# A change to a kernel

A Trainium2 kernel in raw Bass. Each change is traced through the code before it is run; then its result is given, and at the end why.

## The inputs

From the reference program:

~~~python
kernel_name = 'mk_prb_d2_jaxref_r8_184e05'
~~~

The reference program's inputs, by name, type and shape:

~~~text
L0_attn_h_t: float32 [8, 1024, 128]
L0_attn_W_DQ: float32 [128, 32]
L0_attn_b_DQ: float32 [32]
L0_attn_W_UQ: float32 [32, 1024]
L0_attn_b_UQ: float32 [1024]
L0_attn_W_DKV: float32 [128, 32]
L0_attn_b_DKV: float32 [32]
L0_attn_W_UK: float32 [32, 1024]
L0_attn_b_UK: float32 [1024]
L0_attn_W_UV: float32 [32, 1024]
L0_attn_b_UV: float32 [1024]
L0_attn_W_QR: float32 [32, 256]
L0_attn_b_QR: float32 [256]
L0_attn_W_KR: float32 [128, 32]
L0_attn_b_KR: float32 [32]
L0_attn_W_O: float32 [1024, 128]
L0_attn_b_O: float32 [128]
L0_ffn_router_w: float32 [8, 128]
L0_ffn_w_gate: float32 [8, 256, 128]
L0_ffn_w_up: float32 [8, 256, 128]
L0_ffn_w_down: float32 [8, 128, 256]
L1_attn_qkv_w: float32 [384, 128]
L1_attn_qkv_b: float32 [384]
L1_attn_proj_w: float32 [128, 128]
L1_attn_proj_b: float32 [128]
L1_ffn_router_weight: float32 [8, 128]
L1_ffn_router_bias: float32 [8]
L1_ffn_gate_up_proj: float32 [8, 512, 128]
L1_ffn_gate_up_proj_bias: float32 [8, 512]
L1_ffn_down_proj: float32 [8, 128, 256]
L1_ffn_down_proj_bias: float32 [8, 128]
~~~

## The kernel

This version passes the check below. Parts that the changes do not touch are left out, as marked.

~~~python
from contextlib import ExitStack
import numpy as np
import concourse.bass as bass
from concourse import mybir
F32 = mybir.dt.float32
F32R = mybir.dt.float32r
ALU = mybir.AluOpType
ACT = mybir.ActivationFunctionType
X = mybir.AxisListType.X
P = 128
BATCH = 8
SEQ = 1024
NT = SEQ // P
D = 128
BANK = 512
HALVES = SEQ // BANK
LN_EPS = 1e-5
H0, DK, DC, DR = 8, 128, 32, 32
KD = DC + DR
SCALE = 1.0 / float(np.sqrt(DK + DR))
QUAD = P // DC
QUADS = H0 // QUAD
GROUPS = QUADS * NT
TILES = GROUPS * QUAD
STEPS = H0 + TILES
T_LAG = 2
INV_LAG = 1
VALUES_LAG = 3
SCALES_LAG = 7
SCALED_LAG = 8
OUTPUT_LAG = 9
ADDED_LAG = 10
ROUTER_STEP = 8
ROUTER_EXP_STEPS = (18, 20)
GATES_STEP = QUAD + NT * QUAD + 3
UNIT_STEP = STEPS + T_LAG
NORM_STATS = 8
NORM_VAR = 13
NORM_APPLY = 17
NEXT_TRANSPOSE = 14
H1, D1 = 16, 8
EPS1 = 1e-6
E, F = 8, 256
FH = F // P
UNITS = E * FH * HALVES
JITTER2 = 0.02
TOP_K = 4
ALPHA, LIMIT = 1.702, 7.0
MINUS_INF = -3.0e38
EARLY_UNITS = 4
FLOW_SIGMOID = 0
FLOW_SUMS = 4
FLOW_WEIGHTS = (3, 4, 5, 6, 7, 8)
FLOW_BIAS = 22
FLOW_SUMS2 = 11
FLOW_CONSERVED = (10, 11, 12, 13)
FLOW_ALLOC = 14
FLOW_VALUES = 15
FLOW_KV = 19
FLOW_OUT = 22
FLOW_HEADS = 25
FLOW_PROJ = 28
DOWN_LAG = 4
DVE_STEPS = 50
DVE_STEPS_BEFORE = 2
POOL_STEPS = 2 * E + UNITS // 2
def step_of(t):
    return t + (t // (NT * QUAD) + 1) * QUAD
def use_of(w):
    quad, s = divmod(w, QUAD + NT * QUAD)
    if not 0 <= w < STEPS:
        return None, None
    return (quad * QUAD + s, None) if s < QUAD else (None, quad * NT * QUAD + s - QUAD)
def group_at(w, lag):
    t = use_of(w - lag)[1]
    return t // QUAD if t is not None and t % QUAD == QUAD - 1 else None
class Signal:
    def __init__(self, sem, per, start):
        self.sem, self.per, self.start = sem, per, start
    def at(self, b, k):
        return k if b is None else b.times(self.per) + (self.start + k)
class Sequence:
    def __init__(self, engine, index):
        self.engine, self.index, self.products = engine, index, {}
    def times(self, n):
        if n not in self.products:
            self.products[n] = self.engine.snap(self.index * n)
        return self.products[n]
def two_layer_kernel(nc, ins, out):
    with ExitStack() as ctx:
        def sb(name, shape, dt=F32):
            return ctx.enter_context(nc.sbuf_tensor(name, shape, dt))
        def signal(name, per=0, start=0):
            return Signal(ctx.enter_context(nc.semaphore(name)), per, start)
        x_in = sb("x_in", [P, NT, D])
        x_mid = sb("x_mid", [P, NT, D])
        xT = [sb(f"xT{l}", [P, SEQ]) for l in range(2)]
        stats = sb("stats", [P, NT, 6])
        mean_var = sb("mean_var", [P, NT, 2])
# ... lines 100 to 102 left out
        minus_half = sb("minus_half", [P, NT])
        keys = sb("keys", [P, SEQ], F32R)
        q_parts = sb("q_parts", [P, QUAD, 2, SEQ], F32R)
        probs = sb("probs", [P, 3, SEQ])
        probsT = sb("probsT", [P, 2 * QUAD, SEQ])
        latent = sb("latent", [P, NT, DC])
        neg_max = sb("neg_max", [P, 4])
        row_sum = sb("row_sum", [P, 2, QUAD])
        inv_sum = sb("inv_sum", [P, 2, QUAD])
        out_room = sb("out_room", [P, 2, 2, P])
        scale_sb, o_latent = out_room[:, 0, :, :], out_room[:, 1, :, :]
        x_high, x_low = q_parts[:, 0, 0, :], q_parts[:, 0, 1, :]
        w_split = q_parts[:, 1, :, :].rearrange("p a b -> p (a b)").rearrange("p (s h c) -> p s h c", s=4, h=2)
        room = probsT[:, :, :].rearrange("p a b -> p (a b)")
        qkv = room[:, 0:NT * 3 * D].rearrange("p (n c) -> p n c", n=NT)
        weighted = room[:, 3 * SEQ:5 * SEQ].rearrange("p (n c) -> p n c", n=NT)
        tmp = room[:, 5 * SEQ:6 * SEQ].rearrange("p (n c) -> p n c", n=NT)
        v_comp = room[:, 6 * SEQ:7 * SEQ].rearrange("p (n c) -> p n c", n=NT)
        q_normT = room[:, 7 * SEQ:8 * SEQ]
        heads_out, heads_outT = tmp, room[:, 6 * SEQ:7 * SEQ]
        flow_q, flow_k, flow_v = qkv[:, :, 0:D], qkv[:, :, D:2 * D], qkv[:, :, 2 * D:3 * D]
        def heads(x):
            return x.rearrange("p n (h d) -> p n h d", d=D1)
        def per_head(x):
            return x.rearrange("p (n h) -> p n h", n=NT).unsqueeze(3).to_broadcast([P, NT, H1, D1])
        sums_eps = latent[:, :, :].rearrange("p n c -> p (n c)")
        inv_flow = sb("inv_flow", [P, 2, NT * H1])
        conserved = weighted[:, 0:2, D:2 * D]
        sink_alloc = weighted[:, 2, D:2 * D]
        source_exp = weighted[:, 3, D:2 * D]
        kv = weighted[:, 4, D:2 * D]
        source_inv = sb("source_inv", [P, H1])
        logits = sb("logits", [P, NT, E])
        gate_w = sb("gate_w", [P, NT, E])
        r_a, r_b, r_c, r_d, r_e = (sb(f"r_{c}", [P, NT, E]) for c in "abcde")
        rank = sb("rank", [P, NT, E])
        top1, top2, r_s1, r_s2 = (sb(f"top_{c}", [P, NT]) for c in "abcd")
        r_exp = sb("r_exp", [P, 2, NT, E])
        gate_wT = sb("gate_wT", [E, SEQ])
        gate_rows = sb("gate_rows", [P, E // 4, SEQ])
        gate_bc = sb("gate_bc", [P, 2, SEQ])
        ffn_t = sb("ffn_t", [P, 2, BANK])
        ffn_g3, ffn_u4 = sb("ffn_g3", [P, 3, BANK]), sb("ffn_u4", [P, 4, BANK])
        ffn_g = [ffn_g3[:, i, :] for i in range(3)] + [out_room[:, :, :, :].rearrange("p a b c -> p (a b c)")]
        ffn_u = [ffn_u4[:, i, :] for i in range(4)]
        ffn_h4 = sb("ffn_h4", [P, BANK])
        ffn_gu = sb("ffn_gu", [P, 2, BANK])
        pair_a, pair_b = (t[:, 0, :].rearrange("p (n e j) -> p n e j", n=NT, e=E) for t in (ffn_t, ffn_gu))
        y_T = probs[:, 0, :]
        ffn_h = [probs[:, slot, c * BANK:(c + 1) * BANK] for slot in (0, 2) for c in range(2)] + [ffn_h4[:, :]]
        x_norm = [probs[:, l + 1, :].rearrange("p (n d) -> p n d", d=D) for l in range(2)]
        ident = sb("ident", [P, P])
        ones_column = sb("ones", [P, 1])
        ones = ones_column[:, :].to_broadcast([P, P])
        same_head = sb("same_head", [P, H1, D1])
        earlier = sb("earlier", [P, E, E])
        w_q = sb("w_q", [P, H0, P])
        b_q = sb("b_q", [P, H0])
        w_k = sb("w_k", [P, P])
        b_k = sb("b_k", [P, 1])
        w_dkv = sb("w_dkv", [P, DC])
        b_dkv = sb("b_dkv", [P, DC])
        w_o = sb("w_o", [P, QUADS, D])
        b_o = sb("b_o", [P, D])
        w_gate_up = [sb(f"w_gate_up{l}", [P, E * FH, 2, P]) for l in range(2)]
        w_down = [sb(f"w_down{l}", [P, E * FH, D]) for l in range(2)]
        w_router = [sb(f"w_router{l}", [P, E]) for l in range(2)]
        b_router = sb("b_router", [P, E])
        b_gate = sb("b_gate", [P, E * FH])
        b_up = sb("b_up", [P, E * FH])
        b_down = sb("b_down", [E, D])
        w_qkv = sb("w_qkv", [P, 3 * D])
        b_qkv = sb("b_qkv", [P, 3 * D])
        w_proj = sb("w_proj", [P, D])
        b_proj = sb("b_proj", [P, D])
        take = [0]
        def prep(parts, *shape):
            n = int(np.prod(shape))
            v = room[0:parts, take[0]:take[0] + n]
            take[0] += n
            return v.rearrange("p (a b) -> p a b", a=shape[0]) if len(shape) > 1 else v
        uq_T = prep(P, H0, DC + 1)
        uk_T = prep(P, H0, DC)
        uv_T = prep(P, H0, DC)
        wo_heads = prep(P, H0, D)
        b_uv = prep(P, H0)
        dq_T = prep(DC, D)
        b_dq1 = prep(DC + 1, 1)
        q_rope = prep(DC + 1, H0, DR)
        absorbed = prep(DC + 1, H0, P)
        b_o_in = prep(P, D)
        ps = ctx.enter_context(nc.psum_tensor("ps", [P, 8, BANK], F32))
        def banks(a, n=2):
            return ps[:, a:a + n, :].rearrange("p a b -> p (a b)")
        weights_in = signal("weights_in")
        pool_consts = signal("pool_consts")
        prep_mm = signal("prep_mm")
        prep_sb = signal("prep_sb")
        prep_act = signal("prep_act")
        x_loaded = signal("x_loaded", 16, start=16)
        x_taken = signal("x_taken", 1)
        y_stored = signal("y_stored", 16, start=1)
        dve_step = signal("dve_step", DVE_STEPS, start=DVE_STEPS_BEFORE)
        pool_step = signal("pool_step", POOL_STEPS)
        pool_carrier = signal("pool_carrier")
        var_ready = signal("var_ready", 2, start=1)
        rstd_ready = signal("rstd_ready", 2, start=1)
        norm_ready = signal("norm_ready", 2 * NT, start=NT)
        normT_ready = signal("normT_ready", 4, start=2)
        xT_ready = signal("xT_ready", 4, start=2)
        k_proj = signal("k_proj", 1, start=1)
        keys_high = signal("keys_high", 1, start=1)
        keys_ready = signal("keys_ready", 1, start=1)
        latent_mm = signal("latent_mm", 1)
        latent_ready = signal("latent_ready", 1)
        q_proj = signal("q_proj", H0)
        q_high = signal("q_high", H0)
        q_ready = signal("q_ready", H0)
        scores_ready = signal("scores_ready", TILES)
        max_ready = signal("max_ready", TILES)
        exp_done = signal("exp_done", TILES)
        pT_low = signal("pT_low", TILES)
        pT_high = signal("pT_high", TILES)
        low_copied = signal("low_copied", TILES)
        high_copied = signal("high_copied", TILES)
        inv_ready = signal("inv_ready", GROUPS)
        u_ready = signal("u_ready", GROUPS)
        scale_ready = signal("scale_ready", GROUPS)
        u_scaled = signal("u_scaled", GROUPS)
        o_ready = signal("o_ready", GROUPS)
        o_added = signal("o_added", GROUPS)
        x_high_ready = signal("x_high_ready", 2)
        x_low_ready = signal("x_low_ready", 2)
        w_high_ready = signal("w_high_ready", 2 * E * FH)
        w_low_ready = signal("w_low_ready", 2 * E * FH)
        logits_mm = signal("logits_mm", 2)
        shift_ready = signal("shift_ready", 3)
        r_exp_done = signal("r_exp_done", 3)
        gate_ready = signal("gate_ready", 2)
        gateT_mm = signal("gateT_mm", 2)
        gateT_ready = signal("gateT_ready", 2)
        rows_ready = signal("rows_ready", 64)
        gu_ready = signal("gu_ready", 2 * UNITS)
        gate_lim = signal("gate_lim", UNITS)
        tanh_done = signal("tanh_done", 2 * UNITS)
        gate_copied = signal("gate_copied", UNITS)
        up_copied = signal("up_copied", UNITS)
        g_free = signal("g_free", 2 * UNITS)
        gu_done = signal("gu_done", UNITS + UNITS // 2)
        h_ready = signal("h_ready", 2 * UNITS)
        down_done = signal("down_done", 2 * UNITS)
        yT_ready = signal("yT_ready", 4)
        y_mm = signal("y_mm", 4)
        y_added = signal("y_added", 4, start=1)
        qkv_mm = signal("qkv_mm", NT)
        z_ready = signal("z_ready", NT)
        sig_tanh = signal("sig_tanh", 1)
        qk_ready = signal("qk_ready", 1)
        sums_mm = signal("sums_mm", 2)
        sums2_taken = signal("sums2_taken", 1)
        inv_flow_ready = signal("inv_flow_ready", 1)
        weighted_q = signal("weighted_q", 1)
        weighted_k = signal("weighted_k", 1)
        bias_added = signal("bias_added", 1)
        qnT_mm = signal("qnT_mm", 2)
        qnT_ready = signal("qnT_ready", 2)
        conserved_ready = signal("conserved_ready", 1)
        flow_act = signal("flow_act", 2)
        v_ready = signal("v_ready", 1)
        kv_mm = signal("kv_mm", 1)
        kv_ready = signal("kv_ready", 1)
        heads_mm = signal("heads_mm", 2)
# ... lines 275 to 277 left out
        proj_mm = signal("proj_mm", 2)
        proj_added = signal("proj_added", 2)
        loads = [
            (uq_T, "UQ_T"), (uk_T, "UK_T"), (uv_T, "UV_T"), (wo_heads, "W_O"), (b_uv, "b_UV"), (dq_T, "DQ_T"),
            (b_dq1, "b_DQ1"), (q_rope, "Q_rope"), (w_k[:, :], "W_K"), (b_k[:, :], "b_K"), (w_dkv[:, :], "W_DKV"),
            (w_gate_up[0][:, :, :, :], "gate_up0"), (w_down[0][:, :, :], "down0"),
            (w_router[0][:, :], "router0"), (w_qkv[:, :], "W_QKV"), (w_proj[:, :], "W_PROJ"),
            (w_gate_up[1][:, :, :, :], "gate_up1"), (w_down[1][:, :, :], "down1"),
            (w_router[1][:, :], "router1"), (b_gate[:, :], "b_gate"), (b_up[:, :], "b_up"), (b_down[:, :], "b_down"),
        ]
        rows = [(b_dkv, "b_DKV", DC), (b_o_in, "b_O", D), (b_qkv, "b_QKV", 3 * D), (b_proj, "b_PROJ", D),
                (b_router, "b_ROUTER", E)]
        ALL_WEIGHTS = 16 * (len(loads) + len(rows))
        block = ctx.enter_context(nc.Block())
        @block.sync
        def _(sp):
            for dst, name in loads:
                sp.dma_start(dst, ins[name]).then_inc(weights_in.sem, 16)
            for dst, name, n in rows:
                sp.dma_start(dst[:, 0:n], ins[name].partition_broadcast(P)).then_inc(weights_in.sem, 16)
            sp.dma_start(x_in[:, :, :], ins["x"][0, :, :].rearrange("(n p) d -> p n d", p=P)
                         ).then_inc(x_loaded.sem, 16)
            sp.sem_inc(y_stored.sem, 1)
            with sp.Fori(0, BATCH) as index:
                b = Sequence(sp, index)
                sp.wait_ge(x_taken.sem, x_taken.at(b, 1))
                sp.dma_start(x_in[:, :, :], ins["x"][bass.ds(sp.snap((index + 1) % BATCH), 1), :, :].rearrange("a (n p) d -> p (a n) d", p=P)
                             ).then_inc(x_loaded.sem, 16)
                for l in range(2):
                    sp.wait_ge(gateT_ready.sem, gateT_ready.at(b, l + 1))
                    for g in range(E // 4):
                        sp.dma_start(gate_rows[0:97:32, g, :], gate_wT[4 * g:4 * g + 4, :]).then_inc(rows_ready.sem, 16)
                sp.wait_ge(y_added.sem, y_added.at(b, 4))
                sp.dma_start(out[bass.ds(index, 1), :, :].rearrange("a (n p) d -> p (a n) d", p=P), x_mid[:, :, :]
                             ).then_inc(y_stored.sem, 16)
            sp.wait_ge(y_stored.sem, y_stored.per * BATCH + 1)
        @block.gpsimd
        def _(pool):
            nc.gpsimd.memset(minus_half[:, :], -0.5).then_inc(pool_consts.sem, 1)
            nc.gpsimd.memset(ident[:, :], 0.0).then_inc(pool_consts.sem, 1)
            nc.gpsimd.memset(ones_column[:, :], 1.0).then_inc(pool_consts.sem, 1)
            nc.gpsimd.memset(same_head[:, :, :], 1.0).then_inc(pool_consts.sem, 1)
            nc.gpsimd.memset(earlier[:, :, :], 1.0).then_inc(pool_consts.sem, 1)
            pool.wait_ge(pool_consts.sem, 5)
            nc.gpsimd.affine_select(out=ident[:, :], in_=ident[:, :], compare_op=ALU.not_equal, fill=1.0, base=0,
                                    pattern=[[-1, P]], channel_multiplier=1).then_inc(pool_consts.sem, 1)
            nc.gpsimd.affine_select(out=same_head[:, :, :], in_=same_head[:, :, :], compare_op=ALU.is_ge, fill=0.0,
                                    base=0, pattern=[[-D1, H1], [0, D1]], channel_multiplier=1
                                    ).then_inc(pool_consts.sem, 1)
            pool.wait_ge(pool_consts.sem, 7)
            nc.gpsimd.affine_select(out=same_head[:, :, :], in_=same_head[:, :, :], compare_op=ALU.is_ge, fill=0.0,
                                    base=D1 - 1, pattern=[[D1, H1], [0, D1]], channel_multiplier=-1
                                    ).then_inc(pool_consts.sem, 1)
            nc.gpsimd.affine_select(out=earlier[:, :, :], in_=earlier[:, :, :], compare_op=ALU.is_ge, fill=0.0,
                                    base=-1, pattern=[[1, E], [-1, E]], channel_multiplier=0
                                    ).then_inc(pool_consts.sem, 1)
            def inverse_deviation(b, k):
                pool.wait_ge(var_ready.sem, var_ready.at(b, k))
                nc.gpsimd.tensor_tensor(rstd[:, :], var_eps[:, :], minus_half[:, :], ALU.pow
                                        ).then_inc(rstd_ready.sem, 1)
            inverse_deviation(None, 1)
            with pool.Fori(0, BATCH) as index:
                b = Sequence(pool, index)
                steps = 0
                for l in range(2):
                    if l == 1:
                        inverse_deviation(b, 2)
                    for u in range(UNITS):
                        e, c = u // (FH * HALVES), u % HALVES
                        if u == 0 or (u % (FH * HALVES) == 2 and e + 1 < E):
                            to = 0 if u == 0 else e + 1
                            if u == 0:
                                pool.wait_ge(rows_ready.sem, rows_ready.at(b, 32 * (l + 1)))
                            else:
                                pool.wait_ge(h_ready.sem, h_ready.at(b, l * UNITS + u))
                            pool.sem_inc(pool_carrier.sem, 1)
                            nc.gpsimd.partition_broadcast(
                                gate_bc[:, to % 2, :], gate_rows[32 * (to % 4):32 * (to % 4) + 1, to // 4, :]
                            ).then_inc(pool_step.sem, 1)
                            steps += 1
                            pool.wait_ge(pool_step.sem, pool_step.at(b, steps))
                        if l == 1 and u % 2 == 1:
                            if u >= 3:
                                pool.wait_ge(h_ready.sem, h_ready.at(b, UNITS + u - 1))
                            pool.wait_ge(g_free.sem, g_free.at(b, UNITS + u + 1))
                            nc.gpsimd.tensor_tensor(ffn_gu[:, 1, :], ffn_g[u % 4], ffn_u[u % 4], ALU.mult
                                                    ).then_inc(pool_step.sem, 1)
                            steps += 1
                            pool.wait_ge(pool_step.sem, pool_step.at(b, steps))
                        else:
                            pool.wait_ge(gu_done.sem, gu_done.at(b, u + 1 if l == 0 else UNITS + u // 2 + 1))
                        if u >= 5:
                            pool.wait_ge(down_done.sem, down_done.at(b, l * UNITS + u - 4))
                        nc.gpsimd.tensor_tensor(ffn_h[u % 5], ffn_gu[:, u % 2, :],
                                                gate_bc[:, e % 2, c * BANK:(c + 1) * BANK], ALU.mult
                                                ).then_inc(h_ready.sem, 1)
                        if l == 0 and u == NORM_VAR + 1:
                            inverse_deviation(b, 1)
                        if l == 1 and u == FLOW_WEIGHTS[4]:
                            pool.wait_ge(inv_flow_ready.sem, inv_flow_ready.at(b, 1))
                            nc.gpsimd.tensor_tensor(heads(weighted[:, :, D:2 * D]), heads(flow_k),
                                                    per_head(inv_flow[:, 1, :]), ALU.mult).then_inc(weighted_k.sem, 1)
                        if l == 1 and u == FLOW_BIAS:
                            pool.wait_ge(norm_ready.sem, norm_ready.at(b, 2 * NT))
                            nc.gpsimd.tensor_tensor(x_mid[:, :, :], x_mid[:, :, :],
                                                    b_proj[:, :].unsqueeze(1).to_broadcast([P, NT, D]), ALU.add
                                                    ).then_inc(bias_added.sem, 1)
                        if l == 1 and u == FLOW_VALUES:
                            pool.wait_ge(flow_act.sem, flow_act.at(b, 2))
                            nc.gpsimd.tensor_tensor(heads(v_comp), heads(flow_v), per_head(source_exp), ALU.mult
                                                    ).then_inc(v_ready.sem, 1)
                assert steps == POOL_STEPS, steps
        @block.scalar
        def _(act):
            act.wait_ge(weights_in.sem, ALL_WEIGHTS)
            for l in range(2):
                nc.scalar.mul(w_down[l][:, :, :], w_down[l][:, :, :], 0.5).then_inc(prep_act.sem, 1)
            def copy_xT(b, l, before, bank):
                for c in range(2):
                    act.wait_ge(normT_ready.sem, normT_ready.at(b, before + c + 1))
                    nc.scalar.copy(xT[l][:, c * BANK:(c + 1) * BANK], ps[:, bank + c, :]).then_inc(xT_ready.sem, 1)
            def router_exp(b, k):
                act.wait_ge(shift_ready.sem, shift_ready.at(b, k + 1))
                src = r_c if k == 1 else r_a
                nc.scalar.activation(r_exp[:, k % 2, :, :], src[:, :, :], ACT.Exp).then_inc(r_exp_done.sem, 1)
            def copy_gatesT(b, l):
                act.wait_ge(gateT_mm.sem, gateT_mm.at(b, l + 1))
                nc.scalar.copy(gate_wT[:, :], banks(4)[0:E, :]).then_inc(gateT_ready.sem, 1)
            def experts_out(b, l):
                for c in range(HALVES):
                    act.wait_ge(down_done.sem, down_done.at(b, (l + 1) * UNITS))
                    nc.scalar.copy(y_T[:, c * BANK:(c + 1) * BANK], ps[:, 4 + c, :]).then_inc(yT_ready.sem, 1)
            def make_keys_high(b):
                act.wait_ge(k_proj.sem, k_proj.at(b, 1))
                nc.scalar.activation(probs[KD:P, 1, :].bitcast(F32R), banks(6)[KD:P, :], ACT.Identity,
                                     bias=b_k[KD:P, :])
                nc.scalar.activation(keys[0:KD, :], banks(6)[0:KD, :], ACT.Identity, bias=b_k[0:KD, :]
                                     ).then_inc(keys_high.sem, 1)
            copy_xT(None, 0, 0, 6)
            make_keys_high(None)
            with act.Fori(0, BATCH) as index:
                b = Sequence(act, index)
                def query_high(h):
                    act.wait_ge(q_proj.sem, q_proj.at(b, h + 1))
                    nc.scalar.activation(q_parts[:, h % QUAD, 0, :], banks(2 * (h % 2)), ACT.Identity,
                                         bias=b_q[:, h:h + 1]).then_inc(q_high.sem, 1)
                def split_high(l):
                    if l == 0:
                        act.wait_ge(scores_ready.sem, scores_ready.at(b, TILES - 2))
                    else:
                        act.wait_ge(xT_ready.sem, xT_ready.at(b, 2))
                    nc.scalar.copy(x_high, xT[l][:, :]).then_inc(x_high_ready.sem, 1)
                def split_weights_high(l, f):
                    if l == 1 or f >= 4:
                        act.wait_ge(gu_ready.sem, gu_ready.at(b, l * UNITS + (f - 3) * HALVES))
                    nc.scalar.copy(w_split[:, f % 4, 0, :], w_gate_up[l][:, f, :, :].rearrange("p a b -> p (a b)")
                                   ).then_inc(w_high_ready.sem, 1)
                def attention_step(w):
                    t = use_of(w - T_LAG)[1]
                    if t is not None:
                        act.wait_ge(pT_low.sem, pT_low.at(b, t + 1))
                        if t >= 2 * QUAD:
                            act.wait_ge(u_ready.sem, u_ready.at(b, t // QUAD - 1))
                        nc.scalar.copy(probsT[:, t % (2 * QUAD), 0:BANK], ps[:, 4, :]).then_inc(low_copied.sem, 1)
                    h, t = use_of(w)
                    if h is not None:
                        query_high(h)
                    if t is not None:
# ... lines 446 to 448 left out
                        g = t // QUAD
                        if g >= 2 and t % QUAD == 0:
                            act.wait_ge(inv_ready.sem, inv_ready.at(b, g - 1))
                        nc.scalar.activation(probs[:, t % 3, :], banks(2 * (t % 2)), ACT.Exp,
# ... lines 453 to 472 left out
                for u in range(UNITS):
                    if u % HALVES == 0 and u // HALVES + 2 < E * FH:
                        split_weights_high(0, u // HALVES + 2)
                    act.wait_ge(gu_ready.sem, gu_ready.at(b, u + 1))
                    if u >= 2:
# ... lines 478 to 488 left out
                def copies(u):
                    if u >= 4 and u % 2 == 0:
                        act.wait_ge(gu_done.sem, gu_done.at(b, UNITS + (u - 4) // 2 + 1))
                    elif u >= 4:
                        act.wait_ge(h_ready.sem, h_ready.at(b, UNITS + u - 3))
                    act.wait_ge(gu_ready.sem, gu_ready.at(b, UNITS + u + 1))
                    f = u // HALVES
                    nc.scalar.activation(ffn_g[u % 4], ps[:, u % 2, :], ACT.Identity,
                                         bias=b_gate[:, f:f + 1]).then_inc(gate_copied.sem, 1)
                    nc.scalar.activation(ffn_u[u % 4], ps[:, 2 + u % 2, :], ACT.Identity,
                                         bias=b_up[:, f:f + 1]).then_inc(up_copied.sem, 1)
# ... lines 500 to 505 left out
                for u in range(UNITS):
                    if u % HALVES == 0 and u // HALVES + 3 < E * FH:
                        split_weights_high(1, u // HALVES + 3)
                    if u >= EARLY_UNITS:
                        copies(u)
# ... lines 511 to 515 left out
                    if u in (FLOW_SUMS2, FLOW_SUMS2 + 1):
                        c = u - FLOW_SUMS2
                        act.wait_ge(qnT_mm.sem, qnT_mm.at(b, c + 1))
                        nc.scalar.copy(q_normT[:, c * BANK:(c + 1) * BANK], ps[:, 6, :]).then_inc(qnT_ready.sem, 1)
                    if u == FLOW_ALLOC:
                        act.wait_ge(conserved_ready.sem, conserved_ready.at(b, 1))
# ... lines 522 to 524 left out
                    if u == FLOW_HEADS - 1:
                        for c in range(2):
                            act.wait_ge(headsT_mm.sem, headsT_mm.at(b, c + 1))
                            nc.scalar.copy(heads_outT[:, c * BANK:(c + 1) * BANK], ps[:, 6 + c, :]
                                           ).then_inc(headsT_ready.sem, 1)
                    if u == NEXT_TRANSPOSE + 1:
# ... lines 531 to 534 left out
        def _(dve):
            dve.wait_ge(weights_in.sem, ALL_WEIGHTS)
            dve.wait_ge(prep_mm.sem, 1)
            for h in range(H0):
                for half in range(2):
                    nc.vector.tensor_scalar(absorbed[:, h, half * KD:half * KD + DC],
                                            ps[0:DC + 1, 0, h * DC:(h + 1) * DC], SCALE, None, ALU.mult)
                    last = nc.vector.tensor_scalar(absorbed[:, h, half * KD + DC:(half + 1) * KD], q_rope[:, h, :],
                                                   SCALE, None, ALU.mult)
                last.then_inc(prep_sb.sem, 1)
            dve.wait_ge(prep_mm.sem, 2)
# ... lines 546 to 553 left out
            def link(ins, aggregates_next=False):
                count[0] += 1
                ins.then_inc(dve_step.sem, 1)
                dve.wait_ge(dve_step.sem, dve_step.at(b, count[0]))
                if aggregates_next:
                    nc.vector.memset(spare[:, 0:1], 0.0)
            def norm_stats(x, tiles):
                for n in tiles:
                    last = nc.vector.bn_stats(stats[:, n, :], x[:, n, :])
                return last
            def norm_variance():
                for n in range(NT):
                    last = nc.vector.bn_aggr(mean_var[:, n, :], stats[:, n, :])
                link(last)
                nc.vector.tensor_scalar(var_eps[:, :], mean_var[:, :, 1], LN_EPS, None, ALU.add
                                        ).then_inc(var_ready.sem, 1)
            def norm_apply(l, x, tiles):
                for n in tiles:
                    nc.vector.tensor_scalar(x_norm[l][:, n, :], x[:, n, :], mean_var[:, n, 0:1], rstd[:, n:n + 1],
                                            ALU.subtract, ALU.mult).then_inc(norm_ready.sem, 1)
            def make_keys():
                dve.wait_ge(keys_high.sem, keys_high.at(b, 1))
                nc.vector.scalar_tensor_tensor(keys[KD:P, :], banks(6)[KD:P, :], b_k[KD:P, :], probs[KD:P, 1, :],
                                               ALU.add, ALU.subtract).then_inc(keys_ready.sem, 1)
# ... lines 578 to 585 left out
            with dve.Fori(0, BATCH) as index:
                b, count[0] = Sequence(dve, index), 0
                def wide(v):
                    return v.unsqueeze(2).to_broadcast([P, NT, E])
                def ranks():
# ... lines 591 to 595 left out
                    link(nc.vector.tensor_tensor(pair_b, pair_b,
                                                 earlier[:, :, :].unsqueeze(1).to_broadcast([P, NT, E, E]), ALU.mult))
                    yield
                    link(nc.vector.tensor_tensor(pair_a, pair_a, pair_b, ALU.add))
# ... lines 600 to 602 left out
                def route_two():
# ... lines 604 to 612 left out
                    yield from ranks()
                    link(nc.vector.tensor_scalar(r_b[:, :, :], rank[:, :, :], 0.0, MINUS_INF, ALU.is_equal, ALU.mult))
                    yield
                    link(nc.vector.tensor_tensor(r_b[:, :, :], r_b[:, :, :], logits[:, :, :], ALU.add))
# ... lines 617 to 622 left out
                    link(nc.vector.scalar_tensor_tensor(r_d[:, :, :], logits[:, :, :], -1.0, logits[:, :, :],
                                                        ALU.mult, ALU.max))
                    yield
                    for k, (top, total) in enumerate(((top1, r_s1), (top2, r_s2))):
# ... lines 627 to 630 left out
                        link(nc.vector.scalar_tensor_tensor(r_e[:, :, :], r_e[:, :, :], JITTER2, gate_w[:, :, :],
                                                            ALU.mult, ALU.add))
                        yield
                        dve.wait_ge(r_exp_done.sem, r_exp_done.at(b, k + 1))
                        link(nc.vector.scalar_tensor_tensor(r_e[:, :, :], r_e[:, :, :], 0.0, r_exp[:, k, :, :],
                                                            ALU.is_ge, ALU.mult))
                        yield
                        link(nc.vector.tensor_reduce(total[:, :], r_e[:, :, :], X, ALU.add))
# ... lines 639 to 641 left out
                    link(nc.vector.scalar_tensor_tensor(r_e[:, :, :], rank[:, :, :], 0.0, wide(r_s1[:, :]),
                                                        ALU.is_equal, ALU.mult))
                    yield
                    link(nc.vector.scalar_tensor_tensor(r_d[:, :, :], rank[:, :, :], 1.0, wide(r_s2[:, :]),
                                                        ALU.is_equal, ALU.mult))
                    yield
                    nc.vector.tensor_tensor(gate_w[:, :, :], r_e[:, :, :], r_d[:, :, :], ALU.add
                                            ).then_inc(gate_ready.sem, 1)
                    yield
                def route_four():
# ... lines 652 to 662 left out
                    link(nc.vector.scalar_tensor_tensor(r_e[:, :, :], rank[:, :, :], TOP_K - 0.5, r_exp[:, 0, :, :],
                                                        ALU.is_lt, ALU.mult))
                    yield
                    link(nc.vector.tensor_reduce(r_s1[:, :], r_e[:, :, :], X, ALU.add))
                    link(nc.vector.reciprocal(r_s1[:, :], r_s1[:, :]))
                    nc.vector.tensor_tensor(gate_w[:, :, :], r_e[:, :, :], wide(r_s1[:, :]), ALU.mult
                                            ).then_inc(gate_ready.sem, 1)
                    yield
                def experts_add(l):
                    for c in range(2):
                        dve.wait_ge(y_mm.sem, y_mm.at(b, 2 * l + c + 1))
                        nc.vector.tensor_tensor(
                            x_mid[:, 4 * c:4 * c + 4, :], x_mid[:, 4 * c:4 * c + 4, :],
                            ps[:, c, :].rearrange("p (n d) -> p n d", d=D), ALU.add).then_inc(y_added.sem, 1)
                route = route_two()
                def split_low(l):
                    dve.wait_ge(x_high_ready.sem, x_high_ready.at(b, l + 1))
                    nc.vector.tensor_tensor(x_low, xT[l][:, :], x_high.bitcast(F32), ALU.subtract
                                            ).then_inc(x_low_ready.sem, 1)
                def split_weights_low(l, f):
                    dve.wait_ge(w_high_ready.sem, w_high_ready.at(b, l * E * FH + f + 1))
                    nc.vector.tensor_tensor(w_split[:, f % 4, 1, :],
                                            w_gate_up[l][:, f, :, :].rearrange("p a b -> p (a b)"),
                                            w_split[:, f % 4, 0, :].bitcast(F32), ALU.subtract
                                            ).then_inc(w_low_ready.sem, 1)
                def attention_step(w):
# ... lines 689 to 703 left out
                    if t is not None:
                        dve.wait_ge(pT_high.sem, pT_high.at(b, t + 1))
                        if t >= 2 * QUAD:
                            dve.wait_ge(u_ready.sem, u_ready.at(b, t // QUAD - 1))
                        nc.vector.tensor_copy(probsT[:, t % (2 * QUAD), BANK:SEQ], ps[:, 5, :]
                                              ).then_inc(high_copied.sem, 1)
                    g = group_at(w, INV_LAG)
# ... lines 711 to 716 left out
                    if g is not None:
# ... lines 718 to 720 left out
                        nc.vector.tensor_tensor(o_latent[:, g % 2, :], ps[:, 6 + g % 2, 0:P],
                                                scale_sb[:, g % 2, :], ALU.mult).then_inc(u_scaled.sem, 1)
                    g = group_at(w, ADDED_LAG)
                    if g is not None:
# ... lines 725 to 753 left out
                for u in range(UNITS):
                    if u % HALVES == 1 and u // HALVES + 2 < E * FH:
                        split_weights_low(0, u // HALVES + 2)
                    dve.wait_ge(tanh_done.sem, tanh_done.at(b, u + 1))
                    nc.vector.scalar_tensor_tensor(ffn_g[u % 3], ffn_t[:, u % 2, :], 1.0, ps[:, u % 2, :],
                                                   ALU.add, ALU.mult).then_inc(g_free.sem, 1)
                    dve.wait_ge(g_free.sem, g_free.at(b, u + 1))
                    if u >= 2:
                        dve.wait_ge(h_ready.sem, h_ready.at(b, u - 1))
                    nc.vector.tensor_tensor(ffn_gu[:, u % 2, :], ffn_g[u % 3], ps[:, 2 + u % 2, :], ALU.mult
                                            ).then_inc(gu_done.sem, 1)
                    attention_step(UNIT_STEP + u)
# ... lines 766 to 800 left out
                def flow_products(x, total):
                    link(nc.vector.scalar_tensor_tensor(tmp, x, EPS1, total.unsqueeze(1).to_broadcast([P, NT, D]),
                                                        ALU.add, ALU.mult))
                def flow_sums(dst):
                    link(nc.vector.tensor_reduce(dst, tmp.rearrange("p n (h d) -> p (n h) d", d=D1), X, ALU.add))
                def flow_step(u):
                    if u == FLOW_SIGMOID:
                        dve.wait_ge(sig_tanh.sem, sig_tanh.at(b, 1))
                        nc.vector.tensor_scalar(qkv[:, :, 0:2 * D], qkv[:, :, 0:2 * D], 0.5, 0.5, ALU.mult, ALU.add
                                                ).then_inc(qk_ready.sem, 1)
                    if u == FLOW_WEIGHTS[0]:
# ... lines 812 to 823 left out
                    if u == FLOW_WEIGHTS[5]:
                        nc.vector.tensor_tensor(heads(weighted[:, :, 0:D]), heads(flow_q), per_head(inv_flow[:, 0, :]),
                                                ALU.mult).then_inc(weighted_q.sem, 1)
                    if u == FLOW_CONSERVED[0]:
                        dve.wait_ge(sums_mm.sem, sums_mm.at(b, 2))
# ... lines 829 to 841 left out
                    if u == FLOW_VALUES:
                        dve.wait_ge(flow_act.sem, flow_act.at(b, 1))
                        link(nc.vector.tensor_scalar(sink_alloc, sink_alloc, 0.5, 0.5, ALU.mult, ALU.add))
                    if u == FLOW_KV - 1:
                        dve.wait_ge(kv_mm.sem, kv_mm.at(b, 1))
                        link(nc.vector.tensor_reduce(
                            source_inv[:, :], ps[:, 7, 0:NT * H1].rearrange("p (n h) -> p h n", n=NT), X, ALU.add))
                        nc.vector.reciprocal(source_inv[:, :], source_inv[:, :])
                        link(nc.vector.scalar_tensor_tensor(kv, ps[:, 6, 0:D], float(SEQ),
                                                            same_head[:, :, :].rearrange("p h d -> p (h d)"),
                                                            ALU.mult, ALU.mult))
                        nc.vector.tensor_tensor(kv.rearrange("p (h d) -> p h d", d=D1),
                                                kv.rearrange("p (h d) -> p h d", d=D1),
                                                source_inv[:, :].unsqueeze(2).to_broadcast([P, H1, D1]), ALU.mult
                                                ).then_inc(kv_ready.sem, 1)
                    if u == FLOW_OUT - 1:
                        for c in range(2):
                            dve.wait_ge(heads_mm.sem, heads_mm.at(b, c + 1))
                            half = slice(4 * c, 4 * c + 4)
                            nc.vector.tensor_tensor(heads(heads_out[:, half, :]),
                                                    ps[:, 6 + c, :].rearrange("p (n h d) -> p n h d", n=4, d=D1),
                                                    per_head(sink_alloc)[:, half, :, :], ALU.mult
                                                    ).then_inc(heads_ready.sem, 1)
                    if u == FLOW_PROJ - 1:
# ... lines 866 to 872 left out
                for u in range(UNITS):
                    f = u // HALVES
                    if u % HALVES == 1 and f + 3 < E * FH:
                        split_weights_low(1, f + 3)
                    dve.wait_ge(gate_copied.sem, gate_copied.at(b, u + 1))
# ... lines 878 to 883 left out
                    nc.vector.scalar_tensor_tensor(ffn_g[u % 4], ffn_t[:, u % 2, :], 1.0, ffn_g[u % 4],
                                                   ALU.add, ALU.mult).then_inc(g_free.sem, 1)
                    if u % 2 == 0:
                        dve.wait_ge(g_free.sem, g_free.at(b, UNITS + u + 1))
                        if u >= 2:
                            dve.wait_ge(h_ready.sem, h_ready.at(b, UNITS + u - 1))
                        nc.vector.tensor_tensor(ffn_gu[:, 0, :], ffn_g[u % 4], ffn_u[u % 4], ALU.mult
                                                ).then_inc(gu_done.sem, 1)
# ... lines 892 to 897 left out
        def _(pe):
# ... lines 899 to 920 left out
            def transpose_norm(b, l, bank):
                for n in range(NT):
                    pe.wait_ge(norm_ready.sem, norm_ready.at(b, l * NT + n + 1))
                    mm = nc.tensor.transpose(ps[:, bank + n // 4, (n % 4) * P:(n % 4 + 1) * P], x_norm[l][:, n, :],
                                             ident[:, :])
                    if n % 4 == 3:
                        mm.then_inc(normT_ready.sem, 1)
            def key_projection(b, before):
                pe.wait_ge(xT_ready.sem, xT_ready.at(b, before + 2))
                for c in range(HALVES):
                    mm = nc.tensor.matmul(ps[:, 6 + c, :], w_k[:, :], xT[0][:, c * BANK:(c + 1) * BANK],
                                          start=True, stop=True)
                mm.then_inc(k_proj.sem, 1)
            def router(b, l, bank, column):
                for n in range(NT):
                    mm = nc.tensor.matmul(ps[:, bank, column + n * E:column + (n + 1) * E],
                                          xT[l][:, n * P:(n + 1) * P], w_router[l][:, :], start=True, stop=True)
                mm.then_inc(logits_mm.sem, 1)
            def gates_transpose(b, l):
                pe.wait_ge(gate_ready.sem, gate_ready.at(b, l + 1))
                for n in range(NT):
                    mm = nc.tensor.transpose(ps[0:E, 4 + n // 4, (n % 4) * P:(n % 4 + 1) * P], gate_w[:, n, :],
                                             ident[:, :])
                mm.then_inc(gateT_mm.sem, 1)
            def experts(b, l, beside):
                def gate_up(u):
# ... lines 947 to 955 left out
                    if c == 0:
                        pe.wait_ge(w_low_ready.sem, w_low_ready.at(b, l * E * FH + f + 1))
                    half = slice(c * BANK, (c + 1) * BANK)
                    for k, bank in enumerate((u % 2, 2 + u % 2)):
# ... lines 960 to 963 left out
                def down(u):
                    f, c = u // HALVES, u % HALVES
                    pe.wait_ge(h_ready.sem, h_ready.at(b, l * UNITS + u + 1))
                    nc.tensor.matmul(ps[:, 4 + c, :], w_down[l][:, f, :], ffn_h[u % 5], start=(l == 0 and f == 0),
                                     stop=(f == E * FH - 1)).then_inc(down_done.sem, 1)
                def down_biases():
                    pe.wait_ge(gateT_ready.sem, gateT_ready.at(b, 2))
                    for c in range(HALVES):
                        nc.tensor.matmul(ps[:, 4 + c, :], b_down[:, :], gate_wT[:, c * BANK:(c + 1) * BANK],
                                         start=True, stop=False)
# ... lines 974 to 1005 left out
                def scores(t):
                    j, n = t % QUAD, (t // QUAD) % NT
                    if t == 0:
                        pe.wait_ge(keys_ready.sem, keys_ready.at(b, 0))
                    if n == 0:
                        pe.wait_ge(q_ready.sem, q_ready.at(b, (t // (NT * QUAD)) * QUAD + j + 1))
                    for c in range(HALVES):
                        for part in range(2):
                            mm = nc.tensor.matmul(ps[:, 2 * (t % 2) + c, :], q_parts[:, j, part, n * P:(n + 1) * P],
                                                  keys[:, c * BANK:(c + 1) * BANK], start=(part == 0),
                                                  stop=(part == 1))
                    mm.then_inc(scores_ready.sem, 1)
# ... lines 1018 to 1049 left out
                def output(g):
                    pe.wait_ge(u_scaled.sem, u_scaled.at(b, g + 1))
                    nc.tensor.matmul(ps[:, 6 + g % 2, 2 * P:3 * P], o_latent[:, g % 2, :], w_o[:, g // NT, :],
                                     start=True, stop=True).then_inc(o_ready.sem, 1)
                def queries(h):
                    for c in range(HALVES):
                        mm = nc.tensor.matmul(ps[:, 2 * (h % 2) + c, :], w_q[:, h, :],
                                              xT[0][:, c * BANK:(c + 1) * BANK], start=True, stop=True)
                    mm.then_inc(q_proj.sem, 1)
# ... lines 1059 to 1160 left out
def kernel(**inputs):
    import concourse.bacc as _bacc
    from concourse.bass_utils import run_bass_kernel_spmd as _run
    def get(name):
        return np.asarray(inputs[name])
    def head_T(w, heads):
        return w.reshape(w.shape[0], heads, -1).transpose(2, 1, 0)
    def stack(w, bias):
        return np.concatenate([w, bias[None, :]], axis=0)
# ... lines 1170 to 1174 left out
    def gate_up(gate, up):
        return np.stack([w.transpose(2, 0, 1).reshape(D, E * FH, P) for w in (gate, up)], axis=2)
    def down(w):
        return w.transpose(2, 0, 1).reshape(FH, P, E, D).transpose(1, 2, 0, 3).reshape(P, E * FH, D)
    def column(bias):
        return bias.reshape(E * FH, P).T
# ... lines 1181 to 1212 left out
    ins = {k[3:]: nc.dram_tensor(k, v.shape, mybir.dt.from_np(v.dtype), kind="ExternalInput").ap()
           for k, v in arrays.items()}
    out = nc.dram_tensor("out", (BATCH, SEQ, D), F32, kind="ExternalOutput").ap()
# ... lines 1216 to 1220 left out
~~~

## The check

Each version is built for the chip and then run in the instruction-level simulator with its race detector on. The run must end, and the outputs must be finite and agree with the reference within bounds. A version can fail by a data race, a semaphore race, a deadlock, NaN or inf, wrong values, a read of memory that it has not written, or a refusal by the build. The simulator fills memory that was never written with NaN and refuses most reads of bytes that still belong to an earlier tile.

## Change 1, to the kernel above

~~~diff
--- before.py
+++ after.py
@@ -63,7 +63,9 @@
 DOWN_LAG = 4
 DVE_STEPS = 50
 DVE_STEPS_BEFORE = 2
-POOL_STEPS = 2 * E + UNITS // 2
+POOL_STEPS = UNITS // 2
+GATE_SLOTS = 4
+UNITS_EACH = FH * HALVES
 def step_of(t):
     return t + (t // (NT * QUAD) + 1) * QUAD
 def use_of(w):
@@ -139,8 +141,8 @@
         top1, top2, r_s1, r_s2 = (sb(f"top_{c}", [P, NT]) for c in "abcd")
         r_exp = sb("r_exp", [P, 2, NT, E])
         gate_wT = sb("gate_wT", [E, SEQ])
-        gate_rows = sb("gate_rows", [P, E // 4, SEQ])
-        gate_bc = sb("gate_bc", [P, 2, SEQ])
+        gate_bc = sb("gate_bc", [P, GATE_SLOTS, SEQ])
+        gate_rows = nc.dram_tensor("gate_rows", (2, E, SEQ), F32, kind="Internal").ap()
         ffn_t = sb("ffn_t", [P, 2, BANK])
         ffn_g3, ffn_u4 = sb("ffn_g3", [P, 3, BANK]), sb("ffn_u4", [P, 4, BANK])
         ffn_g = [ffn_g3[:, i, :] for i in range(3)] + [out_room[:, :, :, :].rearrange("p a b c -> p (a b c)")]
@@ -204,7 +206,6 @@
         y_stored = signal("y_stored", 16, start=1)
         dve_step = signal("dve_step", DVE_STEPS, start=DVE_STEPS_BEFORE)
         pool_step = signal("pool_step", POOL_STEPS)
-        pool_carrier = signal("pool_carrier")
         var_ready = signal("var_ready", 2, start=1)
         rstd_ready = signal("rstd_ready", 2, start=1)
         norm_ready = signal("norm_ready", 2 * NT, start=NT)
@@ -241,7 +242,8 @@
         gate_ready = signal("gate_ready", 2)
         gateT_mm = signal("gateT_mm", 2)
         gateT_ready = signal("gateT_ready", 2)
-        rows_ready = signal("rows_ready", 64)
+        rows_stored = signal("rows_stored", 32)
+        rows_ready = signal("rows_ready", 2 * E * 16)
         gu_ready = signal("gu_ready", 2 * UNITS)
         gate_lim = signal("gate_lim", UNITS)
         tanh_done = signal("tanh_done", 2 * UNITS)
@@ -305,8 +307,15 @@
                              ).then_inc(x_loaded.sem, 16)
                 for l in range(2):
                     sp.wait_ge(gateT_ready.sem, gateT_ready.at(b, l + 1))
-                    for g in range(E // 4):
-                        sp.dma_start(gate_rows[0:97:32, g, :], gate_wT[4 * g:4 * g + 4, :]).then_inc(rows_ready.sem, 16)
+                    sp.dma_start(gate_rows[l, :, :], gate_wT[:, :]).then_inc(rows_stored.sem, 16)
+                    sp.wait_ge(rows_stored.sem, rows_stored.at(b, 16 * (l + 1)))
+                    for e in range(E):
+                        if e >= GATE_SLOTS:
+                            sp.wait_ge(h_ready.sem, h_ready.at(b, l * UNITS + (e - GATE_SLOTS + 1) * UNITS_EACH))
+                        elif l == 1:
+                            sp.wait_ge(h_ready.sem, h_ready.at(b, UNITS - (GATE_SLOTS - 1 - e) * UNITS_EACH))
+                        sp.dma_start(gate_bc[:, e % GATE_SLOTS, :], gate_rows[l, e, :].partition_broadcast(P)
+                                     ).then_inc(rows_ready.sem, 16)
                 sp.wait_ge(y_added.sem, y_added.at(b, 4))
                 sp.dma_start(out[bass.ds(index, 1), :, :].rearrange("a (n p) d -> p (a n) d", p=P), x_mid[:, :, :]
                              ).then_inc(y_stored.sem, 16)
@@ -344,18 +353,8 @@
                         inverse_deviation(b, 2)
                     for u in range(UNITS):
                         e, c = u // (FH * HALVES), u % HALVES
-                        if u == 0 or (u % (FH * HALVES) == 2 and e + 1 < E):
-                            to = 0 if u == 0 else e + 1
-                            if u == 0:
-                                pool.wait_ge(rows_ready.sem, rows_ready.at(b, 32 * (l + 1)))
-                            else:
-                                pool.wait_ge(h_ready.sem, h_ready.at(b, l * UNITS + u))
-                            pool.sem_inc(pool_carrier.sem, 1)
-                            nc.gpsimd.partition_broadcast(
-                                gate_bc[:, to % 2, :], gate_rows[32 * (to % 4):32 * (to % 4) + 1, to // 4, :]
-                            ).then_inc(pool_step.sem, 1)
-                            steps += 1
-                            pool.wait_ge(pool_step.sem, pool_step.at(b, steps))
+                        if u % UNITS_EACH == 0:
+                            pool.wait_ge(rows_ready.sem, rows_ready.at(b, 16 * (l * E + e + 1)))
                         if l == 1 and u % 2 == 1:
                             if u >= 3:
                                 pool.wait_ge(h_ready.sem, h_ready.at(b, UNITS + u - 1))
@@ -369,7 +368,7 @@
                         if u >= 5:
                             pool.wait_ge(down_done.sem, down_done.at(b, l * UNITS + u - 4))
                         nc.gpsimd.tensor_tensor(ffn_h[u % 5], ffn_gu[:, u % 2, :],
-                                                gate_bc[:, e % 2, c * BANK:(c + 1) * BANK], ALU.mult
+                                                gate_bc[:, e % GATE_SLOTS, c * BANK:(c + 1) * BANK], ALU.mult
                                                 ).then_inc(h_ready.sem, 1)
                         if l == 0 and u == NORM_VAR + 1:
                             inverse_deviation(b, 1)
~~~

### Trace

1. The diff, hunk by hunk.
 - Constants: `POOL_STEPS` falls from `2 * E + UNITS // 2` to `UNITS // 2`; `GATE_SLOTS = 4` and `UNITS_EACH = FH * HALVES` are new.
 - Buffers: SBUF `gate_rows` goes, `gate_bc` grows from 2 to 4 slots, and `gate_rows` becomes an Internal DRAM tensor (2, E, SEQ).
 - Semaphores: `pool_carrier` goes; `rows_stored` (32 per trip) is new; `rows_ready` goes from 64 to `2 * E * 16` per trip.
 - SP: per layer, one store of `gate_wT`, a wait, then eight broadcast loads into `gate_bc`.
 - Pool: the `partition_broadcast` block goes; a `rows_ready` wait at each expert's first unit comes in.
 - Pool product: reads `gate_bc[:, e % GATE_SLOTS, ...]`.

2. Constants by hand. F = 256 and P = 128 give FH = 2; HALVES = 2; UNITS = 8·2·2 = 32; UNITS_EACH = 4. Pool's `steps` now increments only under `l == 1 and u % 2 == 1`, which is 16 times. `POOL_STEPS` is 16, so the assert holds and `pool_step.at(b, steps)` runs 1 to 16 in trip 0 and 17 to 32 in trip 1.

3. Space. `gate_rows` in SBUF held E//4 · SEQ · 4 = 8192 bytes per partition. `gate_bc` grows by two slots of 4096 bytes, also 8192. Net growth is zero, so the total is that of the passing version.

4. Semaphore totals. Per trip, `rows_stored` gets two stores of 16 = 32, its `per`. `rows_ready` gets 2·8·16 = 256, its `per`. At the last trip `rows_ready` reaches 2048 and `rows_stored` 256. The passing `dve_step`, `rows_ready` (512) and `exp_done` (64 per trip) are counts of like kind; no printed limit is near. One semaphore goes and one comes, so the number is unchanged.

5. Does the store read `gate_wT` after it is written? `sp.wait_ge(gateT_ready.sem, gateT_ready.at(b, l + 1))` follows ScalarE's `nc.scalar.copy(gate_wT[:, :], ...)` with its attached increment. Source [8, 1024] and destination `gate_rows[l]` (8, 1024) match, both F32 and HBM to SBUF by SP. It closes for the read.

6. Could `gate_wT` be overwritten while the store reads? The next `copy_gatesT` waits only on `gateT_mm` in the printed lines. The layer-1 copy comes after the layer-0 output has reached `x_mid`, which needs all `h_ready` of layer 0, hence Pool's waits on `rows_ready`. Those loads were issued after SP's wait on `rows_stored`. So the chain store, loads, Pool products, `down_done`, `experts_out`, normalisation, router, `copy_gatesT` orders it, provided routing 1 depends on layer 0's output, as the network does. The next trip's layer 0 copy follows layer 1's `rows_stored` similarly, if its position is after layer 1's experts. The probable call sites are in the left-out lines; the old code had the same dependency through `rows_ready`, with layer 0's router in attention's tail. `gate_wT` read by `down_biases` is untouched.

7. Does the load read the DRAM rows after they land? `sp.wait_ge(rows_stored.sem, rows_stored.at(b, 16 * (l + 1)))` waits for 16 at l = 0 and 32 at l = 1 in trip 0, 48 and 64 in trip 1. Only one store is in flight on this semaphore, so the full count proves landing, which is the completion rule the Trainium skill's DMA page gives. For the store of the next trip over `gate_rows[0]`: have the earlier loads finished? Pool waits for the layer's last load, 16·8, before unit 28; SP then waits for `y_added` at the trip's end, which follows all `h_ready`. Ordered.

8. Now several loads share `rows_ready`. SP issues e = 0, 1, 2, 3 of layer 0 with no wait between them. Pool waits `rows_ready.at(b, 16 * (l * E + e + 1))`, that is 16 before unit 0. Can 16 be met by other increments? Four loads in flight each post up to 16 separate increments, from engines that finish independently. Load 0's slow engine may be missing while load 1's quick engines add their ones. The skill's DMA page describes this exactly: with two DMAs in flight on one semaphore, a wait for 16·(k+1) can pass before DMA k has landed, and it asks for one semaphore per in-flight slot.

9. Does another line keep only one load in flight? Between the loads at e < 4 and l = 0 nothing appears: `if e >= GATE_SLOTS` is false, `elif l == 1` is false. All four are issued together. At e = 4, SP waits `h_ready.at(b, 4)`, i.e. Pool finished expert 0, which says nothing about loads 1 to 3 beyond Pool's wait of 16. So load 4 may overlap them as well. At l = 1, e = 0 waits `h_ready` 32 − 12 = 20, e = 1 waits 24, e = 2 waits 28, e = 3 waits 32; these are passed already once layer 0 is complete, so all four go out together again.

10. Does the passing code have a like pattern that shows the check accepts it? `weights_in` has many DMAs in flight, but its one wait is for the total `ALL_WEIGHTS`. The old `rows_ready` sent two DMAs and waited for 32, both together. `x_loaded` and `y_stored` have one in flight. None waits for a part of the outstanding sum. The new wait of 16 with up to 64 outstanding is a new kind: different increments can meet it.

11. Slot reuse. Load e = 4 into slot 0 waits for `h_ready` 4, products of units 0 to 3, expert 0's. Load 7 waits 16, expert 3's. Layer 1's e = 0 into slot 0 waits 20, the end of layer 0's expert 4; e = 3 waits 32, expert 7. All correct. Across trips layer 0's e = 0 follows `y_added`, after every product. For reading, expert 4 is waited at 80. Slots close.

12. Deadlock. SP's `h_ready` waits concern earlier experts whose rows were already issued, and Pool needs only those. SP reaches `y_added` after expert 7's load, which needs `h_ready` 48 of the trip. No cycle.

13. Removed waits. The old block's `h_ready` wait at every second unit of an expert went with it. The Pool product reading `ffn_gu` still has `gu_done` or `pool_step`, and `ffn_h[u % 5]` reuse still has `down_done`. The removed `partition_broadcast` step has no other consumer.

14. Operands: `gate_rows[l, e, :].partition_broadcast(P)` gives [128, 1024] into `gate_bc[:, slot, :]`, the form that bias rows already use from DRAM; a source may repeat.

15. Weighing. Space, slots, counts and cycles close. The one open fault is step 8: intermediate waits on `rows_ready` with four loads outstanding. It is met at unit 0 of the first trip, whatever the timing, by a detector that judges which increments can meet a wait; the unordered read of `gate_bc` is the same fault seen as memory. The forecast is a semaphore race.

Verdict before the run: it fails with a semaphore race (chance of passing: 12 in 100).

### Result

The version failed with a semaphore race.

~~~text
SemaphoreRace: Pool (I-13167) waits for semaphore $147 rows_ready >= 16, which can be met by SP (I-109) (incremented it to 16) and also by SP (I-112) (incremented it to 64): on hardware the wait may pass after either.
~~~

## Trying a fix

Step 8 found it. Pool (I-13167) is the `rows_ready` >= 16 wait before unit 0; the increments to 16 and 64 by SP (I-109) and SP (I-112) fit loads e = 0 and e = 3, both in flight. Each slot needs its own semaphore.

~~~diff
--- before.py
+++ after.py
@@ -244,5 +244,5 @@
         gateT_ready = signal("gateT_ready", 2)
         rows_stored = signal("rows_stored", 32)
-        rows_ready = signal("rows_ready", 2 * E * 16)
+        rows_ready = [signal(f"rows_ready{i}", 2 * E // GATE_SLOTS * 16) for i in range(GATE_SLOTS)]
         gu_ready = signal("gu_ready", 2 * UNITS)
         gate_lim = signal("gate_lim", UNITS)
@@ -316,5 +316,5 @@
                             sp.wait_ge(h_ready.sem, h_ready.at(b, UNITS - (GATE_SLOTS - 1 - e) * UNITS_EACH))
                         sp.dma_start(gate_bc[:, e % GATE_SLOTS, :], gate_rows[l, e, :].partition_broadcast(P)
-                                     ).then_inc(rows_ready.sem, 16)
+                                     ).then_inc(rows_ready[e % GATE_SLOTS].sem, 16)
                 sp.wait_ge(y_added.sem, y_added.at(b, 4))
                 sp.dma_start(out[bass.ds(index, 1), :, :].rearrange("a (n p) d -> p (a n) d", p=P), x_mid[:, :, :]
@@ -355,5 +355,6 @@
                         e, c = u // (FH * HALVES), u % HALVES
                         if u % UNITS_EACH == 0:
-                            pool.wait_ge(rows_ready.sem, rows_ready.at(b, 16 * (l * E + e + 1)))
+                            slot_rows = rows_ready[e % GATE_SLOTS]
+                            pool.wait_ge(slot_rows.sem, slot_rows.at(b, 16 * ((l * E + e) // GATE_SLOTS + 1)))
                         if l == 1 and u % 2 == 1:
                             if u >= 3:
~~~

Each slot gets four loads per trip, 64 increments, and Pool waits for 16, 32, 48 and 64. The next load of a slot follows an `h_ready` wait, or `y_added` across trips, hence Pool's wait on the load before it. Three more semaphores are needed; the printed signals leave room for them. The remaining risk is a memory race hidden behind this fault, in `gate_wT` or the DRAM rows, though steps 6 and 7 order both. Chance of passing: 86 in 100.

The patched version passed the check.

The pass confirms that a semaphore per slot removes the race and that the three extra semaphores fit; the patched version was not run on a chip. The patch cures the fault: each Pool wait counts only its own slot's loads. It adds no wait and keeps all four loads in flight together, the DRAM round trip and the four slots; its price is the three semaphores. No other printed wait shows the same slip.

## Why change 1 failed

Where several DMAs share one semaphore, an increment that a wait does not count is safe only if it is ordered after that wait or after the increments the wait counted. The loads for experts 1 to 3 were ordered after neither. The Trainium skill's DMA page states the hardware side: the engines finish independently. Before the change, each layer's wait covered both of its row DMAs.

On a chip, `gate_bc` could be read before it had landed: the DMA page reports stale partitions seen on trn2 from this pattern.

The trace in hindsight. The forecast of the trace was right. Steps 8 and 9 decided it.

Step 5 is false in "HBM to SBUF by SP": the store goes from SBUF `gate_wT` to DRAM `gate_rows[l]`. Step 13 is false in "at every second unit of an expert": the removed `h_ready` wait stood at `u % (FH * HALVES) == 2` with `e + 1 < E`, once per expert for seven experts. Step 6 likely misplaces layer 0's router "in attention's tail": `ROUTER_STEP` is 8 and `GATES_STEP` is 4 + 32 + 3 = 39, of `STEPS` = 72, so by these constants it lies in the first part and the middle of attention. Step 10 is false in "its one wait": the ScalarE and VectorE blocks each wait on `weights_in`, both for `ALL_WEIGHTS`. Step 11 is false in "Slots close" for the reads: at the wait for 80, loads 5 to 7 may be outstanding, so that wait has the fault of step 8 too. None of these touches the verdict.

Step 6 rested on left-out call sites of `copy_gatesT` and on an assumed routing order. The patched version keeps the DRAM round trip, slot counts and space, so the pass settles the doubts of steps 3, 6, 7, 11 and 12 for the check, not for the chip.

To carry over. When a change issues several DMAs that share one semaphore and the consumer waits for a part of their total, check that every increment a wait does not count is ordered after that wait or after the increments it counts. A semaphore for each in-flight slot is one way to get this, if the slot's next DMA is issued only after the wait on the one before.
